# Start-up of the attention pipeline: load order and semaphores, the first batch's masked keys, norm of batch 1, early scores and projections, lane zeroing

A Trainium2 kernel in raw Bass, reviewed for correctness before it was run.

## The reference

~~~python
import numpy as np
import jax
import jax.numpy as jnp
def _softmax(x, axis=-1):
    return jax.nn.softmax(x, axis=axis)
def _gelu(x):
    return jax.nn.gelu(x, approximate=True)
def _silu(x):
    return jax.nn.silu(x)
def _sigmoid(x):
    return jax.nn.sigmoid(x)
def _layernorm(x, axis=-1, eps=1e-05):
    m = jnp.mean(x, axis=axis, keepdims=True)
    v = jnp.var(x, axis=axis, keepdims=True)
    return (x - m) / jnp.sqrt(v + eps)
def _scatter_add(tgt, idx, src, axis=0):
    return tgt.at[idx].add(src)
def _segment_sum(src, seg, n):
    return jax.ops.segment_sum(src, seg, n)
kernel_name = 'mk_adaln_d1_jaxref_r8_9ac680'
def setup_inputs(seed: int=0):
    np.random.seed(seed)
    _w = jnp.asarray
    def _L0_attn_setup():
        import jax, jax.numpy as jnp
        import numpy as np
        B, S, D = (1, 512, 128)
        H, W = (16, 64)
        HD = D // H
        key = jax.random.key(seed)
        k1, k2, k3 = jax.random.split(key, 3)
        x = jax.random.normal(k1, (B, S, D), dtype=jnp.float32)
        w_qkv = jax.random.normal(k2, (D, 3 * D), dtype=jnp.float32) * 0.02
        w_out = jax.random.normal(k3, (D, D), dtype=jnp.float32) * 0.02
        return {'x': x, 'w_qkv': w_qkv, 'w_out': w_out}
    _L0_attn_in = _L0_attn_setup()
    def _L0_ffn_setup():
        import jax, jax.numpy as jnp
        import numpy as np
        DIM = 128
        HID = 352
        E = 8
        TOPK = 2
        B, S = (4, 128)
        key = jax.random.key(seed)
        k_x, k_g, k1, k2, k3 = jax.random.split(key, 5)
        scale_d = 1.0 / np.sqrt(DIM)
        scale_h = 1.0 / np.sqrt(HID)
        return {'x': jax.random.normal(k_x, (B, S, DIM), dtype=jnp.float32), 'Wg': jax.random.normal(k_g, (E, DIM), dtype=jnp.float32) * scale_d, 'W1': jax.random.normal(k1, (E, HID, DIM), dtype=jnp.float32) * scale_d, 'W3': jax.random.normal(k3, (E, HID, DIM), dtype=jnp.float32) * scale_d, 'W2': jax.random.normal(k2, (E, DIM, HID), dtype=jnp.float32) * scale_h}
    _L0_ffn_in = _L0_ffn_setup()
    _L0_c = _w((lambda *s: np.random.randn(*s).astype(np.float32) * 0.05)(8, 128))
    _L0_wmod = _w((lambda *s: np.random.randn(*s).astype(np.float32) * 0.05)(128, 6 * 128) * 128 ** (-0.5))
    _d = {'L0_attn_x': _L0_attn_in['x'], 'L0_attn_w_qkv': _L0_attn_in['w_qkv'], 'L0_attn_w_out': _L0_attn_in['w_out'], 'L0_ffn_Wg': _L0_ffn_in['Wg'], 'L0_ffn_W1': _L0_ffn_in['W1'], 'L0_ffn_W3': _L0_ffn_in['W3'], 'L0_ffn_W2': _L0_ffn_in['W2'], 'L0_c': _L0_c, 'L0_wmod': _L0_wmod}
    _x0 = _d['L0_attn_x']
    _d['L0_attn_x'] = jax.random.normal(jax.random.fold_in(jax.random.key(seed), 1), (8, 256, 128), dtype=_x0.dtype)
    del _x0
    return _d
def reference(L0_attn_x, L0_attn_w_qkv, L0_attn_w_out, L0_ffn_Wg, L0_ffn_W1, L0_ffn_W3, L0_ffn_W2, L0_c, L0_wmod):
    def _L0_attn_ref(x, w_qkv, w_out):
        import jax, jax.numpy as jnp
        import numpy as np
        B, S, D = (1, 512, 128)
        H, W = (16, 64)
        HD = D // H
        b, s, d = x.shape
        qkv = x @ w_qkv
        q, k, v = jnp.split(qkv, 3, axis=-1)
        to_heads = lambda t: t.reshape(b, s, H, HD).transpose(0, 2, 1, 3)
        q, k, v = map(to_heads, (q, k, v))
        C = s // W
        qc = q.reshape(b, H, C, W, HD)
        kc = k.reshape(b, H, C, W, HD)
        vc = v.reshape(b, H, C, W, HD)
        zero = jnp.zeros_like(kc[:, :, :1])
        k_prev = jnp.concatenate([zero, kc[:, :, :-1]], axis=2)
        v_prev = jnp.concatenate([jnp.zeros_like(vc[:, :, :1]), vc[:, :, :-1]], axis=2)
        kcat = jnp.concatenate([k_prev, kc], axis=3)
        vcat = jnp.concatenate([v_prev, vc], axis=3)
        scores = jnp.einsum('bhcqd,bhckd->bhcqk', qc, kcat) / HD ** 0.5
        wq = jnp.arange(W)
        jk = jnp.arange(2 * W)
        ci = jnp.arange(C)
        causal = wq[:, None] + W >= jk[None, :]
        valid = ci[:, None, None] * W + jk[None, None, :] - W >= 0
        mask = causal[None] & valid
        scores = jnp.where(mask[None, None], scores, -jnp.inf)
        attn = jax.nn.softmax(scores, axis=-1)
        out = jnp.einsum('bhcqk,bhckd->bhcqd', attn, vcat)
        out = out.reshape(b, H, s, HD).transpose(0, 2, 1, 3).reshape(b, s, d)
        return out @ w_out
    def _L0_ffn_ref(x, Wg, W1, W3, W2):
        import jax, jax.numpy as jnp
        import numpy as np
        DIM = 128
        HID = 352
        E = 8
        TOPK = 2
        B, S = (4, 128)
        Bsz, Ssz, D = x.shape
        xt = x.reshape(Bsz * Ssz, D)
        scores = xt @ Wg.T
        top_vals, top_idx = jax.lax.top_k(scores, TOPK)
        weights = jax.nn.softmax(top_vals, axis=-1)
        h1 = jnp.einsum('td,ehd->teh', xt, W1)
        h3 = jnp.einsum('td,ehd->teh', xt, W3)
        expert_out = jnp.einsum('teh,edh->ted', jax.nn.silu(h1) * h3, W2)
        idx = top_idx[:, :, None]
        sel = jnp.take_along_axis(expert_out, idx, axis=1)
        out = jnp.sum(sel * weights[:, :, None], axis=1)
        return out.reshape(Bsz, Ssz, D)
    x = L0_attn_x
    mod = (_silu(L0_c) @ L0_wmod).reshape(L0_c.shape[0], 6, 1, -1)
    sa, ca, ga, sb, cb, gb = (mod[:, 0], mod[:, 1], mod[:, 2], mod[:, 3], mod[:, 4], mod[:, 5])
    ga = (2 * (ga >= 0) - 1) * jnp.maximum(jnp.abs(ga), 0.25)
    gb = (2 * (gb >= 0) - 1) * jnp.maximum(jnp.abs(gb), 0.25)
    h = _layernorm(x, axis=-1) * (1 + ca) + sa
    x = x + ga * _L0_attn_ref(h, L0_attn_w_qkv, L0_attn_w_out)
    h = _layernorm(x, axis=-1) * (1 + cb) + sb
    x = x + gb * _L0_ffn_ref(h, L0_ffn_Wg, L0_ffn_W1, L0_ffn_W3, L0_ffn_W2)
    return x
_drawn_inputs = setup_inputs
def setup_inputs(seed=0):
    import zlib
    import numpy as np
    out = dict(_drawn_inputs(seed))
    spreads = {}
    factors = {'L0_attn_w_qkv': 8.0, 'L0_attn_w_out': 8.0}
    for name, (base, spread) in spreads.items():
        noise = np.random.default_rng([zlib.crc32(name.encode()), seed]).standard_normal(out[name].shape)
        drawn = base * np.exp(spread * noise) if base else spread * noise
        out[name] = jnp.asarray(drawn.astype(out[name].dtype))
    for name, factor in factors.items():
        out[name] = (out[name] * factor).astype(out[name].dtype)
    return out
~~~

## The kernel before

This version passed the check below.

Parts that the change does not touch are left out, as marked.

~~~python
from contextlib import ExitStack
import concourse.bass as bass
from concourse import mybir
F32 = mybir.dt.float32
BF16 = mybir.dt.bfloat16
I32 = mybir.dt.int32
U32 = mybir.dt.uint32
ALU = mybir.AluOpType
ACT = mybir.ActivationFunctionType
AX_X = mybir.AxisListType.X
P = 128
B, S, D = 8, 256, 128
H, W = 16, 64
HD = D // H
E, TOPK, HID = 8, 2, 352
EPS = 1e-5
NT = B * S // P
TOKENS = B * S
REGION = TOKENS + P
N_ROWS = E * REGION + P
N_SLOTS = -(-(TOPK * TOKENS // P + E - 1) // 4) * 4
COUNTED = B - 3
N_EARLY = (COUNTED * TOPK * S - E * (P - 1)) // P
N_LATE = N_SLOTS - N_EARLY
PARTS = B
PART = NT // PARTS
POOL_PARTS = (0, 2, 4, 6)
PAY = D + 1
HIDP = 384
KT = HIDP // P
WE = 2 * HID + KT * D
LANE = 40
WIN = W + S
OUT_OF_RANGE = 1.0e6
MASKED = -1.0e30
G = 2 * B
RCOLS = 72
CF = {}
CR = {}
CB = {}
# ... lines 41 to 46 left out
N_CF = _columns(CF, [("ident", P), ("headmask", H), ("iota8", E), ("base8", E), ("tokid", 2 * NT),
                     ("padrow", PAY), ("half", NT)])
N_CR = _columns(CR, [("steps", E * NT), ("tri8", E * E), ("slot", N_LATE * E), ("region", E), ("fours", N_LATE // 4)])
N_CB = _columns(CB, [("ident", P), ("before", P), ("ones", P), ("region", E), ("late", 4 * W), ("none", 4 * W)])
CB_USED = CB["late"][0] + W
def build(nc, x, c_t, wqkv, wout, wmod, wg_t, we, cf, cr, cb, out):
    routed = nc.dram_tensor("routed", [N_ROWS, PAY], F32, kind="Internal").ap()
    ranked = nc.dram_tensor("ranked", [TOPK * TOKENS, D], F32, kind="Internal").ap()
    mod_rows = nc.dram_tensor("mod_rows", [B, 4 * D], F32, kind="Internal").ap()
    with ExitStack() as ctx:
        def sb(name, shape, dt=F32):
            return ctx.enter_context(nc.sbuf_tensor(name, shape, dt))
        def sem(name):
            return ctx.enter_context(nc.semaphore(name))
        pairs = [ctx.enter_context(nc.psum_tensor(f"pair{i}", [P, 1024], F32)) for i in range(4)]
        bank = [pairs[i // 2][:, (i % 2) * 512:(i % 2) * 512 + 512] for i in range(8)]
        X, Y, Z = pairs[0], pairs[1], pairs[2]
        Z0, Z1, M0, M1 = bank[4], bank[5], bank[6], bank[7]
        S_BANKS = (bank[0], bank[1], bank[2], bank[3])
        F_BANKS = (bank[0], bank[1], bank[4], bank[5])
        XT_BANK, H1_BANK, H3_BANK = bank[2], (bank[3], bank[0]), (bank[7], bank[1])
        GT_BANK, Y_BANK = (bank[5], bank[4]), bank[6]
# ... lines 69 to 160 left out
        def cb_(name):
            a, z = CB[name]
            return cb_sb[:, a:z]
        ident, ident_b, headmask = cf_("ident"), cb_("ident"), cf_("headmask")
        ones_b = cb_("ones")
        late = cb_sb[:, CB["late"][0]:CB["late"][0] + W]
# ... lines 167 to 172 left out
        def mod(b, which):
            return mod_bc[:, (b * 4 + which) * D:(b * 4 + which + 1) * D]
        def x_tile(t):
            return x_all[:, t, :]
        ld_c = sem("ld_c")
        ld_x0 = sem("ld_x0")
        ld_w = sem("ld_w")
        ld_m = sem("ld_m")
        ld_b = sem("ld_b")
        ld_o = sem("ld_o")
        ld_x = sem("ld_x")
        ld_e = sem("ld_e")
        mod_out = sem("mod_out")
# ... lines 186 to 188 left out
        mod_t_mm = sem("mod_t_mm")
        mod_t_ready = sem("mod_t_ready")
        mod_mm = sem("mod_mm")
        mod_done = sem("mod_done")
        zeroed = sem("zeroed")
        lanes_zeroed = sem("lanes_zeroed")
        quad_ready = sem("quad_ready")
        perm_ready = sem("perm_ready")
        s_done = sem("s_done")
# ... lines 198 to 209 left out
        rstd_ready = sem("rstd_ready")
        normed_ready = sem("normed_ready")
        nt_done = sem("nt_done")
        ht_ready = sem("ht_ready")
        qk_done = sem("qk_done")
        q_copied = sem("q_copied")
        k_copied = sem("k_copied")
        qm_ready = sem("qm_ready")
        km_pool = sem("km_pool")
        km_dve = sem("km_dve")
        v_done = sem("v_done")
        v_copied = sem("v_copied")
        rt_done = sem("rt_done")
        sums_inverted = sem("sums_inverted")
        on_ready = sem("on_ready")
        ont_done = sem("ont_done")
        ont_copied = sem("ont_copied")
# ... lines 227 to 283 left out
        def finish_part(eng, i):
            part = slice(PART * i, PART * i + PART)
            gb = mod(i, 3).unsqueeze(1).to_broadcast([P, PART, D])
            eng.tensor_tensor(fin_b[:, part, :], fin_b[:, part, :], gb, ALU.mult).then_inc(gated_part[i], 1)
            eng.wait_ge(gated_part[i], 1)
            eng.tensor_tensor(fin_b[:, part, :], fin_b[:, part, :], x_all[:, part, :], ALU.add).then_inc(part_done[i], 1)
        def late_fours(eng):
            eng.wait_ge(fours_ready, 1)
            return eng.value_load(table[0:1, 2 * N_SLOTS + E:2 * N_SLOTS + E + 1],
                                  min_val=(TOPK * TOKENS // P - N_EARLY) // 4, max_val=N_LATE // 4)
        WARM = (8, 5)
        def pad(eng, e, done):
            row = eng.value_load(table[0:1, 2 * N_SLOTS + e:2 * N_SLOTS + e + 1], min_val=0, max_val=N_ROWS - P)
            eng.dma_start(routed[bass.ds(row, P), :], cf_("padrow")).then_inc(done, 16)
        ACT_PADS = (5, 6, 7)
        STAGES = (("x", 2), ("h", 1), ("t", 0), ("y", -1))
        LOOPED = N_EARLY - 3
        STRAIGHT = LOOPED + 4
# ... lines 302 to 311 left out
                step(n * 4 + (LOOPED + r), (LOOPED + r) % 4, [c for c, d in STAGES if d < 3 - r], lambda at: None)
        def after(s, n):
            return not isinstance(s, int) or s >= n
        @block.sync
        def _(sp):
            xv = x.rearrange("b (a p) d -> p (b a) d", p=P)
            sp.dma_start(x_all[:, 0:2, :], xv[:, 0:2, :]).then_inc(ld_x0, 16)
            sp.dma_start(ct_sb[:, :], c_t).then_inc(ld_c, 16)
            sp.dma_start(wmod_sb[:, 0:2 * D], wmod[:, 0:2 * D]).then_inc(ld_c, 16)
            sp.dma_start(cf_sb[:, :], cf).then_inc(ld_x0, 16)
            sp.dma_start(wqkv_sb[:, :], wqkv).then_inc(ld_w, 16)
            sp.dma_start(wmod_sb[:, 2 * D:6 * D], wmod[:, 2 * D:6 * D]).then_inc(ld_m, 16)
            sp.dma_start(cb_sb[:, :], cb[:, 0:CB_USED]).then_inc(ld_b, 16)
            sp.dma_start(x_all[:, 2:NT, :], xv[:, 2:NT, :]).then_inc(ld_x, 16)
            wv = wout.rearrange("(j r e) n -> r j e n", j=4, r=2)
            for r in range(2):
                sp.dma_start(wout_sb[64 * r:64 * r + 64, :], wv[r]).then_inc(ld_o, 16)
            sp.dma_start(wg_sb[:, :], wg_t).then_inc(ld_o, 16)
            sp.dma_start(cr_sb[:, :], cr).then_inc(ld_o, 16)
            sp.wait_ge(mod_done, 1)
# ... lines 332 to 373 left out
        @block.tensor
        def _(pe):
            mm = pe.matmul
            def warm_up(n):
                for _ in range(n):
                    mm(bank[2], idle[:, 0:P], idle[:, :], start=True, stop=True)
            def norm_t(b):
                pe.wait_ge(normed_ready, b + 1)
                pe.transpose(M0[:, 0:P], normed[:, 0, :], ident)
                pe.transpose(M0[:, P:2 * P], normed[:, 1, :], ident).then_inc(nt_done, 1)
            def project_qk(b):
                pe.wait_ge(ht_ready, b + 1)
                mm(M0[:, 0:S], wqkv_sb[:, 0:D], h_t[:, W:WIN], start=True, stop=True)
                mm(M0[:, S:2 * S], wqkv_sb[:, D:2 * D], h_t[:, W:WIN], start=True, stop=True).then_inc(qk_done, 1)
            def project_v():
                for c in range(4):
                    last = mm(M1[:, c * P:(c + 1) * P], h_t[:, c * W:c * W + 2 * W], wqkv_sb[:, 2 * D:3 * D],
                              start=True, stop=True)
                last.then_inc(v_done, 1)
            def scores(g):
                b, pair = g // 2, g % 2
                par = b % 2
                if g >= 2:
                    pe.wait_ge(exp_x, g - 1)
                if g >= 1:
                    pe.wait_ge(max_y, g)
                for n in range(2):
                    for a in range(2):
                        for i in range(2):
                            sv = S_BANKS[2 * i + n].rearrange("p (s k) -> p s k", s=4)
                            mm(half(sv, a)[:, :, W:2 * W], half(ident_b, i)[:, 64 * i:64 * i + 64],
                               half(late, i).unsqueeze(1).to_broadcast([W, 4, W]), start=True, stop=False,
                               skip_group_check=True)
                if pair == 0:
                    pe.wait_ge(k_copied, b + 1)
                    pe.wait_ge(km_pool, b + 1)
                    if b == 0:
                        pe.wait_ge(km_dve, 1)
                for a in range(2):
                    c = 2 * pair + a
                    for j in range(4):
                        last = mm(half(S_BANKS[j], a), group(q_sb, j)[:, c * W:c * W + W],
                                  group(km[par], j)[:, :, c * W:c * W + 2 * W], start=False, stop=True,
                                  skip_group_check=True)
                last.then_inc(s_done, 1)
            def neg_max_t(g):
                pe.wait_ge(nd_ready, g + 1)
                for quad in range(4):
                    last = mm(M1[:, quad * P:quad * P + P], nd_high[:, quad, :, :, 1].rearrange("p j i -> p (j i)"), ident_b, start=True, stop=True)
                last.then_inc(t_done, 1)
            def scores_t(g):
                b, pair = g // 2, g % 2
                par = b % 2
                pe.wait_ge(negt_ready, g + 1)
# ... lines 428 to 495 left out
            GATE_AT, PREFIX_AT = 4 * RCOLS, 2 * P
            def gate(e, m):
                pe.wait_ge(h2t_copied, e + 1)
                for p in range(2):
                    at = GATE_AT + p * E
                    last = mm(m[:, at:at + E], h2_t[:, p, :], wg_sb[:, :], start=True, stop=True,
                              skip_group_check=True)
                last.then_inc(gate_done, 1)
            def prefix(e, m):
                pe.wait_ge(hot_ready, e + 1)
                for p in range(2):
                    at = m[:, PREFIX_AT + p * E:PREFIX_AT + (p + 1) * E]
                    mm(at, cb_("before"), hot_b[:, p, :], start=True, stop=False, skip_group_check=True)
                    if p:
                        mm(at, ones_b, hot_b[:, 0, :], start=False, stop=False, skip_group_check=True)
                    last = mm(at, ones_b, hot_sum[:, :], start=False, stop=True, skip_group_check=True)
                last.then_inc(prefix_done, 1)
            def count(m):
                mm(m[:, 0:E], ones_b, hot_sum[:, :], start=True, stop=True).then_inc(count_done, 1)
            def period0(b):
                if b < B:
                    scores(2 * b + 1)
                if b >= 2:
                    pe.wait_ge(exp_z, 2 * b)
                    h2_transpose(b - 2, Z1)
                if b + 1 < B:
                    project_qk(b + 1)
                if b >= 1:
                    pv(2 * b - 1)
                if b + 1 < B:
                    pe.wait_ge(negt_ready, 2 * b + 1)
                    project_v()
# ... lines 528 to 532 left out
                if b + 1 < B:
                    pe.wait_ge(k_copied, b + 2)
                if b >= 2:
                    pe.wait_ge(x2_ready, b - 1)
                    gate(b - 2, M0)
                if b >= 1:
                    output_t(b - 1)
                if b < B:
                    if b + 1 < B:
                        pe.wait_ge(v_copied, b + 2)
                    else:
                        pe.wait_ge(count_read, 1)
                    neg_max_t(2 * b + 1)
            def period1(b):
                if b + 1 < B:
                    scores(2 * b + 2)
                if b >= 1:
                    pe.wait_ge(exp_z, 2 * b + 1)
                    on_transpose(b - 1, Z1)
                pv(2 * b)
                if b >= 2:
                    pe.wait_ge(sc8_ready, b - 1)
                    prefix(b - 2, M0)
                if b >= 1:
                    out_project(b - 1, M0)
                scores_t(2 * b + 1)
                if b >= 1:
                    pe.wait_ge(x2_ready, b)
                if b >= 2:
                    pe.wait_ge(junk_ready, b - 1)
                if b + 2 < B:
                    norm_t(b + 2)
                if b + 1 < B:
                    neg_max_t(2 * b + 2)
            pe.wait_ge(idle_ready, 1)
            warm_up(WARM[0])
            pe.wait_ge(ld_c, 32)
            pe.wait_ge(silu_done, 1)
            mm(Z0[:, 0:B], wmod_sb[:, D:2 * D], silu_c[:, :], start=True, stop=True)
            mm(Z0[:, B:2 * B], wmod_sb[:, 0:D], silu_c[:, :], start=True, stop=True).then_inc(mod_t_mm, 1)
            warm_up(WARM[1])
            pe.wait_ge(ld_x0, 32)
            norm_t(0)
            pe.wait_ge(ld_m, 16)
            mm(Z1[0:B, :], silu_c[:, :], wmod_sb[:, 2 * D:6 * D], start=True, stop=True).then_inc(mod_mm, 1)
            pe.wait_ge(ld_w, 16)
            project_qk(0)
            project_v()
            pe.wait_ge(ld_b, 16)
            scores(0)
            norm_t(1)
            pe.wait_ge(v_copied, 1)
            neg_max_t(0)
            pe.wait_ge(mod_t_ready, 1)
            pe.wait_ge(mod_done, 1)
            pe.wait_ge(ld_o, 64)
            for b in range(B):
                period0(b)
                period1(b)
            pe.wait_ge(ld_e, 16)
# ... lines 593 to 597 left out
            def step(s, r, stages, aside):
                if "h" in stages:
                    n = (r + 1) % 2
                    pe.wait_ge(xt_copied, s + 2)
                    mm(H1_BANK[n][:, 0:HID], x_t[n][:, :], weights((r + 1) % 4, 0, HID), start=True,
                       stop=True).then_inc(h1_done, 1)
                    mm(H3_BANK[n][:, 0:HID], x_t[n][:, :], weights((r + 1) % 4, HID, HID), start=True,
# ... lines 605 to 612 left out
                if "x" in stages:
# ... lines 614 to 618 left out
                    aside("before x")
                    pe.transpose(XT_BANK[:, 0:P], xt_in[q][:, 0:D], ident).then_inc(xt_done, 1)
                if "y" in stages:
                    n = (r - 1) % 2
# ... lines 623 to 630 left out
            def aside(i, at):
# ... lines 632 to 641 left out
                if at == "before x":
                    if i == 0:
                        pe.wait_ge(max_y, G)
                    if i == 2:
                        pe.wait_ge(ont_copied, B)
# ... lines 647 to 664 left out
            def count_all(m):
                at = m[:, 0:E]
                mm(at, ones_b, hot_sum[:, :], start=True, stop=False, skip_group_check=True)
                mm(at, ones_b, hot_2[:, :], start=False, stop=True, skip_group_check=True).then_inc(count_done, 1)
            over_slots(pe, step, aside)
        @block.scalar
        def _(act):
            act.wait_ge(ld_c, 32)
            act.activation(silu_c[:, :], ct_sb[:, :], ACT.Silu).then_inc(silu_done, 1)
            act.activation(warm[:, :], ct_sb[:, 0:1], ACT.Exp)
            def modulate(b):
                act.wait_ge(nt_done, b + 1)
                if b >= 1:
                    act.wait_ge(v_done, b)
                act.activation(h_t[:, W:WIN], M0[:, 0:S], ACT.Identity, bias=mod_t[:, B + b:B + b + 1],
                               scale=mod_t[:, b:b + 1]).then_inc(ht_ready, 1)
            def copy_qk(b):
                k_to = k_sb[b % 2]
                act.wait_ge(qk_done, b + 1)
                if b >= 1:
                    act.wait_ge(qm_ready, b)
                act.activation(q_sb[:, :], M0[:, 0:S], ACT.Copy, scale=float(HD) ** -0.5).then_inc(q_copied, 1)
                act.copy(k_to[:, 0:W], M0[:, S:S + 1].to_broadcast([P, W]))
                act.copy(k_to[:, W:WIN], M0[:, S:2 * S]).then_inc(k_copied, 1)
            def copy_v(b):
                act.wait_ge(v_done, b + 1)
                act.copy(v_lane[b % 2][:, :, HD:2 * HD],
                         M1.rearrange("p (h e) -> p h e", e=HD)).then_inc(v_copied, 1)
            def exp_to(g, half):
                src, done = (X, exp_x) if half == 0 else (Z, exp_z)
                act.wait_ge(f_done, g + 1)
                act.activation(pt[:, 2 * half:2 * half + 2, :].rearrange("p j k -> p (j k)"), src[:, :],
                               ACT.Exp).then_inc(done, 1)
# ... lines 698 to 700 left out
            def copy_output(g):
                act.wait_ge(pv_done, g + 1)
                if g >= 2:
                    act.wait_ge(rt_done, g // 2)
                act.copy(o_sb[:, g % 2, :, :].rearrange("p r q -> p (r q)"), Z0[:, 0:2 * P]).then_inc(o_copied, 1)
            def copy_on_t(e, m):
                act.wait_ge(ont_done, e + 1)
# ... lines 708 to 727 left out
            def period1(b):
# ... lines 729 to 733 left out
                exp_to(2 * b + 1, 0)
                if b + 1 < B:
                    copy_neg_max(2 * b + 2)
                if b + 1 < B:
                    exp_to(2 * b + 1, 1)
                if b + 2 < B:
                    modulate(b + 2)
            act.wait_ge(mod_t_ready, 1)
            act.wait_ge(zeroed, 1)
            act.wait_ge(lanes_zeroed, 6)
            act.wait_ge(ld_x0, 32)
            modulate(0)
            copy_qk(0)
            copy_v(0)
            modulate(1)
            copy_neg_max(0)
            for b in range(B):
                period0(b)
                period1(b)
            def silu_h1(s, r):
                n = (r + 1) % 2
# ... lines 755 to 802 left out
        def _(dve):
# ... lines 804 to 811 left out
            for i in range(2):
                last = dve.memset(gated[i][:, HID:HIDP], 0.0)
            last.then_inc(zeroed, 1)
            def norm_stats(t, n):
                for i in range(t, t + n):
                    last = dve.bn_stats(stats[:, i, :], x_all[:, i, :])
# ... lines 818 to 821 left out
                dve.tensor_scalar(veps[:, t:t + n], mv[:, :].rearrange("p (t k) -> p t k", k=2)[:, t:t + n, 1],
                                  EPS, None, ALU.add).then_inc(var_ready, 1)
            def norm(b, group_n):
                dve.wait_ge(rstd_ready, group_n)
                if b >= 1:
                    dve.wait_ge(nt_done, b)
                for p in range(2):
                    t = b * 2 + p
                    last = dve.tensor_scalar(normed[:, p, :], x_tile(t), mv[:, 2 * t:2 * t + 1],
                                             rstd[:, t:t + 1], ALU.subtract, ALU.mult)
                last.then_inc(normed_ready, 1)
            def neg_max(g):
                dve.wait_ge(s_done, g + 1)
                if g >= 1:
                    dve.wait_ge(t_done, g)
                for half, (src, done) in enumerate(((X, max_x), (Y, max_y))):
                    dve.tensor_reduce(nd[:, :, 2 * half:2 * half + 2, 0].rearrange("p s j -> p j s"),
                                      src[:, :].rearrange("p (j s k) -> p j s k", j=2, s=4), AX_X, ALU.max,
                                      negate=True).then_inc(done, 1)
                dve.wait_ge(max_y, g + 1)
                dve.tensor_tensor(nd[:, :, :, 1], nd[:, :, :, 0], nd_high[:, :, :, 0, 1],
                                  ALU.subtract).then_inc(rest_ready, 1)
                dve.wait_ge(rest_ready, g + 1)
                dve.tensor_tensor(nd[:, :, :, 2], nd[:, :, :, 1], nd_high[:, :, :, 1, 1],
                                  ALU.subtract).then_inc(nd_ready, 1)
            def divide_output(e):
                dve.wait_ge(rt_done, e + 1)
# ... lines 849 to 851 left out
                dve.tensor_tensor(o_n[:, :, :].rearrange("p a (r g d) -> p (a r) g d", r=2, g=8),
                                  rv[:, :, 0:64].rearrange("p x (g d) -> p x g d", g=8),
                                  rden[:, :, :].unsqueeze(3).to_broadcast([P, 4, 8, HD]),
                                  ALU.mult).then_inc(on_ready, 1)
            def add_residual(e, m):
                dve.wait_ge(y_done, e + 1)
# ... lines 858 to 889 left out
            GATE_AT, PREFIX_AT = 4 * RCOLS, 2 * P
# ... lines 891 to 911 left out
            def place_rows(e, m):
                dve.wait_ge(prefix_done, e + 1)
                dve.tensor_tensor(junk[:, :, :, :], hot[:, :, :, :],
                                  m[:, PREFIX_AT:PREFIX_AT + 2 * E].rearrange("p (a e) -> p a e", a=2).unsqueeze(2)
                                  .to_broadcast([P, 2, TOPK, E]), ALU.mult).then_inc(junk_ready, 1)
            def choose_rows(e):
                dve.wait_ge(hot2_ready, e + 1)
# ... lines 919 to 926 left out
            def table_tiles(early):
                dve.wait_ge(count_read, 1 if early else 2)
                link(dve.scalar_tensor_tensor(out=n_e[:, :], in0=ends[:, :], scalar=float(P - 1) if early else 0.0,
                                              in1=cf_("base8", 1), op0=ALU.subtract, op1=ALU.subtract))
# ... lines 931 to 940 left out
            def table_passed(n):
                slots = cr_("slot").rearrange("p (s e) -> p s e", e=E)[:, 0:n, :]
                link(dve.tensor_tensor(ge[:, 0:n, :], slots, cum_e[:, :].unsqueeze(1).to_broadcast([1, n, E]), ALU.is_ge))
                dve.tensor_reduce(slot_e[:, 0:n], ge[:, 0:n, :], AX_X, ALU.add)
                link(dve.tensor_tensor(ge_t[:, 0:n, :], ge[:, 0:n, :], jump[:, :].unsqueeze(1).to_broadcast([1, n, E]),
                                       ALU.mult))
            def table_rows(n, first):
                link(dve.tensor_reduce(slot_t[:, 0:n], ge_t[:, 0:n, :], AX_X, ALU.add))
                dve.tensor_scalar(slot_e[:, 0:n], slot_e[:, 0:n], float(E - 1), None, ALU.min)
                slots = cr_("slot").rearrange("p (s e) -> p s e", e=E)[:, 0:n, 0]
                link(dve.scalar_tensor_tensor(out=slot_t[:, 0:n], in0=slot_t[:, 0:n], scalar=used[:, 0:1], in1=slots,
                                              op0=ALU.add, op1=ALU.add))
                dve.tensor_scalar(table[:, N_SLOTS + first:N_SLOTS + first + n], slot_e[:, 0:n], float(WE), None, ALU.mult)
                dve.tensor_scalar(table[:, first:first + n], slot_t[:, 0:n], float(E * REGION // P), float(P),
                                  ALU.min, ALU.mult).then_inc(table_ready, 1)
            def table_used():
                link(dve.tensor_scalar(taken[:, 1:], cum_e[:, :], float(N_EARLY), None, ALU.min))
                link(dve.tensor_tensor(used[:, 0:E], taken[:, 1:], taken[:, 0:E], ALU.subtract))
                link(dve.tensor_tensor(hop[:, :], used[:, 1:], used[:, 0:E], ALU.subtract))
                link(dve.tensor_tensor(hop[:, :], hop[:, :], cr_("region"), ALU.add))
            dve.wait_ge(ld_x0, 32)
            norm_stats(0, 2)
            dve.tensor_reduce(quadmask[:, :], headmask.rearrange("p (j s) -> p s j", s=4), AX_X,
                              ALU.add).then_inc(quad_ready, 1)
            dve.wait_ge(mod_t_mm, 1)
            dve.tensor_scalar(mod_t[:, 0:B], Z0[:, 0:B], 1.0, None, ALU.add)
            dve.tensor_copy(mod_t[:, B:2 * B], Z0[:, B:2 * B]).then_inc(mod_t_ready, 1)
            norm(0, 1)
            dve.wait_ge(mod_mm, 1)
            gates = Z1[0:B, :].rearrange("b (k d) -> b k d", k=4)[:, 0:4:3, :]
            mod_g = mod_s[:, :].rearrange("b (k d) -> b k d", k=4)[:, 0:4:3, :]
            dve.tensor_scalar(mod_s[:, D:2 * D], Z1[0:B, 2 * D:3 * D], 1.0, None, ALU.add)
            link(dve.tensor_scalar(mod_a[:, :, :], gates, -1.0, None, ALU.mult))
            dve.tensor_copy(mod_s[:, 2 * D:3 * D], Z1[0:B, D:2 * D])
            link(dve.tensor_tensor(mod_b[:, :, :], mod_a[:, :, :], gates, ALU.max))
            link(dve.tensor_scalar(mod_b[:, :, :], mod_b[:, :, :], 0.25, None, ALU.max))
            link(dve.tensor_scalar(mod_a[:, :, :], gates, 0.0, 2.0, ALU.is_ge, ALU.mult))
            dve.scalar_tensor_tensor(out=mod_g, in0=mod_a[:, :, :], scalar=-1.0, in1=mod_b[:, :, :], op0=ALU.add,
                                     op1=ALU.mult).then_inc(mod_done, 1)
            dve.wait_ge(quad_ready, 1)
            dve.wait_ge(k_copied, 1)
            dve.tensor_tensor(km[0][:, 2:4, :], k_sb[0][:, :].unsqueeze(1).to_broadcast([P, 2, WIN]),
                              quadmask[:, 2:4].unsqueeze(2).to_broadcast([P, 2, WIN]), ALU.mult).then_inc(km_dve, 1)
            dve.wait_ge(ld_x, 16)
            norm_stats(2, 2)
            norm(1, 2)
            dve.wait_ge(zeroed, 1)
            neg_max(0)
            dve.wait_ge(ld_b, 16)
            dve.tensor_copy(hot_sum[:, :], cb_("region"))
            dve.memset(taken[:, 0:1], 0.0)
            dve.memset(used[:, :], 0.0)
            dve.wait_ge(ld_o, 64)
            def period0(b):
                if b < B:
                    neg_max(2 * b + 1)
                if b == B - 1:
                    read_counts(M1, 1)
                if b >= 1:
                    divide_output(b - 1)
                if b >= 2:
                    choose_experts(b - 2, M0)
                if b == 0:
                    norm_stats(4, 4)
                if b == 1:
                    norm_stats(12, 4)
                if b + 2 < B:
                    norm(b + 2, 3 if b < 2 else 4 if b < 4 else 5)
            def period1(b):
                if b + 1 < B:
                    neg_max(2 * b + 2)
                if b == 0:
                    norm_stats(8, 4)
                    dve.wait_ge(mod_in, 16)
                if b == B - 1:
# ... lines 1016 to 1019 left out
                if b >= 1:
                    add_residual(b - 1, M0)
                if b >= 2:
                    place_rows(b - 2, M0)
                if b >= 1:
                    stats_2(b - 1)
# ... lines 1026 to 1037 left out
            def rank_weights():
                dve.wait_ge(ex_ready, 2)
                link(dve.tensor_scalar(exd[:, :], ex[:, :], 1.0, None, ALU.add))
                link(dve.reciprocal(w_hi[:, :], exd[:, :]))
                dve.tensor_tensor(w_lo[:, :], ex[:, :], w_hi[:, :], ALU.mult).then_inc(w_ready, 1)
            def aside(i, at):
                if i == 1 and at == "c":
# ... lines 1045 to 1085 left out
            def step(s, r, stages, aside):
                aside("a")
                if "h" in stages:
# ... lines 1089 to 1093 left out
                    dve.tensor_tensor(gated[n][:, 0:HID], H3_BANK[n][:, 0:HID], act1[n][:, :],
                                      ALU.mult).then_inc(gated_ready, 1)
                aside("b")
                if "h" in stages:
# ... lines 1098 to 1110 left out
            for i in range(PARTS):
                dve.wait_ge(weighted, i + 1)
                for t in range(PART * i, PART * (i + 1)):
                    last = dve.scalar_tensor_tensor(out=fin_b[:, t, :], in0=fin_y[:, t, 0, :], scalar=w_hi[:, t:t + 1],
                                                    in1=fin_b[:, t, :], op0=ALU.mult, op1=ALU.add)
                last.then_inc(summed, 1)
                if i not in POOL_PARTS:
                    dve.wait_ge(summed, i + 1)
                    finish_part(dve, i)
        @block.gpsimd
        def _(pool):
            slots = counter(pool, "slots")
            for v in v_lane:
                pool.memset(v[:, :, :].rearrange("p h e -> p (h e)"), 0.0).then_inc(lanes_zeroed, 1)
            pool.wait_ge(lanes_zeroed, 2)
            for v in v_lane:
                pool.memset(v[:, :, 3 * HD:4 * HD], 1.0).then_inc(lanes_zeroed, 1)
            pool.wait_ge(lanes_zeroed, 4)
            for v in v_lane:
                pool.memset(v[0:W, 0:H, 3 * HD:4 * HD], 0.0).then_inc(lanes_zeroed, 1)
            pool.wait_ge(lanes_zeroed, 6)
            def inv_std(count, t, n):
                pool.wait_ge(var_ready, count)
                pool.tensor_tensor(rstd[:, t:t + n], veps[:, t:t + n], cf_("half")[:, 0:n], ALU.pow).then_inc(rstd_ready, 1)
            def inv_std2(e):
                pool.wait_ge(var2_ready, e + 1)
                pool.tensor_tensor(rstd2[:, :], veps2[:, :], cf_("half")[:, 0:2], ALU.pow).then_inc(rstd2_ready, 1)
            def gate_wout(b):
                if b >= 1:
                    pool.wait_ge(y_done, b)
                pool.tensor_tensor(wout_g[:, :], wout_sb[:, :], mod(b, 0), ALU.mult).then_inc(woutg_ready, 1)
            def mask_q(b):
                pool.wait_ge(q_copied, b + 1)
                if b >= 2:
                    pool.wait_ge(f_done, 2 * b - 2)
                pool.tensor_tensor(qm[b % 2][:, :, :], q_sb[:, :].unsqueeze(1).to_broadcast([P, 4, S]),
                                   quadmask[:, :].unsqueeze(2).to_broadcast([P, 4, S]),
                                   ALU.mult).then_inc(qm_ready, 1)
            def mask_k(b, quads):
                pool.wait_ge(k_copied, b + 1)
                if b >= 2:
                    pool.wait_ge(s_done, 2 * b - 2)
                pool.tensor_tensor(km[b % 2][:, 0:quads, :], k_sb[b % 2][:, :].unsqueeze(1).to_broadcast([P, quads, WIN]),
                                   quadmask[:, 0:quads].unsqueeze(2).to_broadcast([P, quads, WIN]),
                                   ALU.mult).then_inc(km_pool, 1)
            def rows_chosen(e):
                pool.wait_ge(rows_ready, e + 1)
                pool.wait_ge(pay_ready, e + 1)
            def scatter_tile(e, p):
                for k in range(TOPK):
                    at = bass.IndirectOffsetOnAxis(ap=row_u[e % 2][:, 2 * p + k:2 * p + k + 1], axis=0)
                    pool.indirect_dma_start(routed[:, :], at, pay[e % 2][:, p, k, :], None).then_inc(scattered[e % 2], 16)
            pool.wait_ge(ld_x0, 32)
            inv_std(1, 0, 2)
            block4 = ident.rearrange("p (j k d) -> p j k d", j=4, k=4)
            pool.tensor_copy(perm_o[:, 0:64].rearrange("p (j k d) -> p j k d", j=4, k=2), block4[:, :, 0:2, :])
            pool.tensor_copy(perm_o[:, 64:RCOLS].rearrange("p (j k) -> p j k", j=4),
                             block4[:, :, 2:4, 0]).then_inc(perm_ready, 1)
            pool.wait_ge(quad_ready, 1)
            mask_k(0, 2)
            mask_q(0)
            inv_std(2, 2, 2)
            pool.wait_ge(ld_o, 64)
            for p in range(2):
                pool.dma_start(routed[E * REGION + p * W:E * REGION + (p + 1) * W, :],
                               cf_("padrow", W)).then_inc(scattered[p], 16)
            inv_std(3, 4, 4)
            for b in range(B):
                if b + 1 < B:
                    mask_k(b + 1, 4)
                if b >= 3:
                    pool.wait_ge(pv_done, 2 * b)
                    scatter_tile(b - 3, 1)
                if b + 1 < B:
                    mask_q(b + 1)
                if b == 0:
                    inv_std(4, 8, 4)
                    pool.wait_ge(mod_in, 16)
                if b == 1:
                    inv_std(5, 12, 4)
                if b >= 1:
                    inv_std2(b - 1)
                if b >= 2:
                    rows_chosen(b - 2)
                    scatter_tile(b - 2, 0)
                gate_wout(b)
            pool.wait_ge(pv_done, G)
            scatter_tile(B - 3, 1)
            inv_std2(B - 1)
            def store(s, q):
                pool.reg_add(slots, slots, 1)
                pool.wait_ge(ld_x0, 32)
                pool.wait_ge(ye_copied, slots)
                pool.wait_ge(ix_ready, slots)
                pool.indirect_dma_start(ranked[:, :], bass.IndirectOffsetOnAxis(ap=ix_u[q][:, 0:1], axis=0),
                                        y_sb[q][:, :], None, bounds_check=TOPK * TOKENS - 1,
                                        oob_is_err=False).then_inc(y_out[q], 16)
            rows_chosen(B - 2)
# ... lines 1209 to 1225 left out
def constants():
# ... lines 1227 to 1239 left out
    put("steps", np.tile(np.arange(NT) * P, E))
# ... lines 1241 to 1248 left out
    put("region", np.tile(np.arange(E) * (REGION // P), (P, 1)))
# ... lines 1250 to 1254 left out
def kernel(L0_attn_x, L0_attn_w_qkv, L0_attn_w_out, L0_ffn_Wg, L0_ffn_W1, L0_ffn_W3, L0_ffn_W2, L0_c, L0_wmod):
# ... lines 1256 to 1270 left out
    args = {k: nc.dram_tensor(k, w.shape, mybir.dt.from_np(w.dtype), kind="ExternalInput").ap()
            for k, w in arrays.items()}
    out = nc.dram_tensor("out", [B, S, D], F32, kind="ExternalOutput").ap()
# ... lines 1274 to 1277 left out
~~~

## The change

The change shortens the time before the attention pipeline runs steadily. The first DMA now carries four token tiles and the constants get their own semaphore, so both early batches are normalised from one statistics pass. Batch 0's key projection is also written to a spare PSUM bank, from which VectorE builds all four masked-key groups directly. Batch 1's transposes go to that same bank, and its q/k projection and the second score group move ahead of the loop. Lane zeroing is split per buffer and spread over GpSimd's idle time, and a few extra warm-up matmuls keep TensorE busy.

~~~diff
--- before.py
+++ after.py
@@ -175,8 +175,9 @@
         def x_tile(t):
             return x_all[:, t, :]
         ld_c = sem("ld_c")
         ld_x0 = sem("ld_x0")
+        ld_f = sem("ld_f")
         ld_w = sem("ld_w")
         ld_m = sem("ld_m")
         ld_b = sem("ld_b")
         ld_o = sem("ld_o")
@@ -216,8 +217,9 @@
         k_copied = sem("k_copied")
         qm_ready = sem("qm_ready")
         km_pool = sem("km_pool")
         km_dve = sem("km_dve")
+        kz_done = sem("kz_done")
         v_done = sem("v_done")
         v_copied = sem("v_copied")
         rt_done = sem("rt_done")
         sums_inverted = sem("sums_inverted")
@@ -290,9 +292,9 @@
         def late_fours(eng):
             eng.wait_ge(fours_ready, 1)
             return eng.value_load(table[0:1, 2 * N_SLOTS + E:2 * N_SLOTS + E + 1],
                                   min_val=(TOPK * TOKENS // P - N_EARLY) // 4, max_val=N_LATE // 4)
-        WARM = (8, 5)
+        WARM = (8, 2, 1, 3)
         def pad(eng, e, done):
             row = eng.value_load(table[0:1, 2 * N_SLOTS + e:2 * N_SLOTS + e + 1], min_val=0, max_val=N_ROWS - P)
             eng.dma_start(routed[bass.ds(row, P), :], cf_("padrow")).then_inc(done, 16)
         ACT_PADS = (5, 6, 7)
@@ -314,16 +316,16 @@
             return not isinstance(s, int) or s >= n
         @block.sync
         def _(sp):
             xv = x.rearrange("b (a p) d -> p (b a) d", p=P)
-            sp.dma_start(x_all[:, 0:2, :], xv[:, 0:2, :]).then_inc(ld_x0, 16)
+            sp.dma_start(x_all[:, 0:4, :], xv[:, 0:4, :]).then_inc(ld_x0, 16)
             sp.dma_start(ct_sb[:, :], c_t).then_inc(ld_c, 16)
             sp.dma_start(wmod_sb[:, 0:2 * D], wmod[:, 0:2 * D]).then_inc(ld_c, 16)
-            sp.dma_start(cf_sb[:, :], cf).then_inc(ld_x0, 16)
+            sp.dma_start(cf_sb[:, :], cf).then_inc(ld_f, 16)
+            sp.dma_start(wmod_sb[:, 2 * D:6 * D], wmod[:, 2 * D:6 * D]).then_inc(ld_m, 16)
             sp.dma_start(wqkv_sb[:, :], wqkv).then_inc(ld_w, 16)
-            sp.dma_start(wmod_sb[:, 2 * D:6 * D], wmod[:, 2 * D:6 * D]).then_inc(ld_m, 16)
             sp.dma_start(cb_sb[:, :], cb[:, 0:CB_USED]).then_inc(ld_b, 16)
-            sp.dma_start(x_all[:, 2:NT, :], xv[:, 2:NT, :]).then_inc(ld_x, 16)
+            sp.dma_start(x_all[:, 4:NT, :], xv[:, 4:NT, :]).then_inc(ld_x, 16)
             wv = wout.rearrange("(j r e) n -> r j e n", j=4, r=2)
             for r in range(2):
                 sp.dma_start(wout_sb[64 * r:64 * r + 64, :], wv[r]).then_inc(ld_o, 16)
             sp.dma_start(wg_sb[:, :], wg_t).then_inc(ld_o, 16)
@@ -376,12 +378,12 @@
             mm = pe.matmul
             def warm_up(n):
                 for _ in range(n):
                     mm(bank[2], idle[:, 0:P], idle[:, :], start=True, stop=True)
-            def norm_t(b):
+            def norm_t(b, m):
                 pe.wait_ge(normed_ready, b + 1)
-                pe.transpose(M0[:, 0:P], normed[:, 0, :], ident)
-                pe.transpose(M0[:, P:2 * P], normed[:, 1, :], ident).then_inc(nt_done, 1)
+                pe.transpose(m[:, 0:P], normed[:, 0, :], ident)
+                pe.transpose(m[:, P:2 * P], normed[:, 1, :], ident).then_inc(nt_done, 1)
             def project_qk(b):
                 pe.wait_ge(ht_ready, b + 1)
                 mm(M0[:, 0:S], wqkv_sb[:, 0:D], h_t[:, W:WIN], start=True, stop=True)
                 mm(M0[:, S:2 * S], wqkv_sb[:, D:2 * D], h_t[:, W:WIN], start=True, stop=True).then_inc(qk_done, 1)
@@ -403,13 +405,14 @@
                             sv = S_BANKS[2 * i + n].rearrange("p (s k) -> p s k", s=4)
                             mm(half(sv, a)[:, :, W:2 * W], half(ident_b, i)[:, 64 * i:64 * i + 64],
                                half(late, i).unsqueeze(1).to_broadcast([W, 4, W]), start=True, stop=False,
                                skip_group_check=True)
-                if pair == 0:
+                if g == 0:
+                    pe.wait_ge(q_copied, 1)
+                    pe.wait_ge(km_dve, 1)
+                elif pair == 0:
                     pe.wait_ge(k_copied, b + 1)
-                    pe.wait_ge(km_pool, b + 1)
-                    if b == 0:
-                        pe.wait_ge(km_dve, 1)
+                    pe.wait_ge(km_pool, b)
                 for a in range(2):
                     c = 2 * pair + a
                     for j in range(4):
                         last = mm(half(S_BANKS[j], a), group(q_sb, j)[:, c * W:c * W + W],
@@ -512,14 +515,14 @@
                 last.then_inc(prefix_done, 1)
             def count(m):
                 mm(m[:, 0:E], ones_b, hot_sum[:, :], start=True, stop=True).then_inc(count_done, 1)
             def period0(b):
-                if b < B:
+                if 1 <= b < B:
                     scores(2 * b + 1)
                 if b >= 2:
                     pe.wait_ge(exp_z, 2 * b)
                     h2_transpose(b - 2, Z1)
-                if b + 1 < B:
+                if 1 <= b < B - 1:
                     project_qk(b + 1)
                 if b >= 1:
                     pv(2 * b - 1)
                 if b + 1 < B:
@@ -543,8 +546,11 @@
                     else:
                         pe.wait_ge(count_read, 1)
                     neg_max_t(2 * b + 1)
             def period1(b):
+                if b == 0:
+                    pe.wait_ge(max_y, 2)
+                    warm_up(WARM[3])
                 if b + 1 < B:
                     scores(2 * b + 2)
                 if b >= 1:
                     pe.wait_ge(exp_z, 2 * b + 1)
@@ -560,9 +566,9 @@
                     pe.wait_ge(x2_ready, b)
                 if b >= 2:
                     pe.wait_ge(junk_ready, b - 1)
                 if b + 2 < B:
-                    norm_t(b + 2)
+                    norm_t(b + 2, M0)
                 if b + 1 < B:
                     neg_max_t(2 * b + 2)
             pe.wait_ge(idle_ready, 1)
             warm_up(WARM[0])
@@ -570,21 +576,27 @@
             pe.wait_ge(silu_done, 1)
             mm(Z0[:, 0:B], wmod_sb[:, D:2 * D], silu_c[:, :], start=True, stop=True)
             mm(Z0[:, B:2 * B], wmod_sb[:, 0:D], silu_c[:, :], start=True, stop=True).then_inc(mod_t_mm, 1)
             warm_up(WARM[1])
-            pe.wait_ge(ld_x0, 32)
-            norm_t(0)
             pe.wait_ge(ld_m, 16)
             mm(Z1[0:B, :], silu_c[:, :], wmod_sb[:, 2 * D:6 * D], start=True, stop=True).then_inc(mod_mm, 1)
+            pe.wait_ge(ld_f, 16)
+            norm_t(0, M0)
+            warm_up(WARM[2])
             pe.wait_ge(ld_w, 16)
+            pe.wait_ge(ht_ready, 1)
+            pe.wait_ge(mod_t_ready, 1)
+            mm(Z0[:, 0:S], wqkv_sb[:, D:2 * D], h_t[:, W:WIN], start=True, stop=True).then_inc(kz_done, 1)
             project_qk(0)
             project_v()
             pe.wait_ge(ld_b, 16)
             scores(0)
-            norm_t(1)
+            norm_t(1, Z0)
+            pe.wait_ge(k_copied, 1)
+            project_qk(1)
+            scores(1)
             pe.wait_ge(v_copied, 1)
             neg_max_t(0)
-            pe.wait_ge(mod_t_ready, 1)
             pe.wait_ge(mod_done, 1)
             pe.wait_ge(ld_o, 64)
             for b in range(B):
                 period0(b)
@@ -671,24 +683,27 @@
         def _(act):
             act.wait_ge(ld_c, 32)
             act.activation(silu_c[:, :], ct_sb[:, :], ACT.Silu).then_inc(silu_done, 1)
             act.activation(warm[:, :], ct_sb[:, 0:1], ACT.Exp)
-            def modulate(b):
+            def modulate(b, m):
                 act.wait_ge(nt_done, b + 1)
                 if b >= 1:
                     act.wait_ge(v_done, b)
-                act.activation(h_t[:, W:WIN], M0[:, 0:S], ACT.Identity, bias=mod_t[:, B + b:B + b + 1],
+                act.activation(h_t[:, W:WIN], m[:, 0:S], ACT.Identity, bias=mod_t[:, B + b:B + b + 1],
                                scale=mod_t[:, b:b + 1]).then_inc(ht_ready, 1)
             def copy_qk(b):
                 k_to = k_sb[b % 2]
                 act.wait_ge(qk_done, b + 1)
                 if b >= 1:
                     act.wait_ge(qm_ready, b)
+                    act.wait_ge(s_done, 2 * b)
                 act.activation(q_sb[:, :], M0[:, 0:S], ACT.Copy, scale=float(HD) ** -0.5).then_inc(q_copied, 1)
                 act.copy(k_to[:, 0:W], M0[:, S:S + 1].to_broadcast([P, W]))
                 act.copy(k_to[:, W:WIN], M0[:, S:2 * S]).then_inc(k_copied, 1)
             def copy_v(b):
                 act.wait_ge(v_done, b + 1)
+                if b < 2:
+                    act.wait_ge(lanes_zeroed, 3 * b + 3)
                 act.copy(v_lane[b % 2][:, :, HD:2 * HD],
                          M1.rearrange("p (h e) -> p h e", e=HD)).then_inc(v_copied, 1)
             def exp_to(g, half):
                 src, done = (X, exp_x) if half == 0 else (Z, exp_z)
@@ -736,17 +751,16 @@
                     copy_neg_max(2 * b + 2)
                 if b + 1 < B:
                     exp_to(2 * b + 1, 1)
                 if b + 2 < B:
-                    modulate(b + 2)
+                    modulate(b + 2, M0)
             act.wait_ge(mod_t_ready, 1)
             act.wait_ge(zeroed, 1)
-            act.wait_ge(lanes_zeroed, 6)
-            act.wait_ge(ld_x0, 32)
-            modulate(0)
+            act.wait_ge(ld_f, 16)
+            modulate(0, M0)
             copy_qk(0)
             copy_v(0)
-            modulate(1)
+            modulate(1, Z0)
             copy_neg_max(0)
             for b in range(B):
                 period0(b)
                 period1(b)
@@ -957,10 +971,11 @@
                 link(dve.tensor_scalar(taken[:, 1:], cum_e[:, :], float(N_EARLY), None, ALU.min))
                 link(dve.tensor_tensor(used[:, 0:E], taken[:, 1:], taken[:, 0:E], ALU.subtract))
                 link(dve.tensor_tensor(hop[:, :], used[:, 1:], used[:, 0:E], ALU.subtract))
                 link(dve.tensor_tensor(hop[:, :], hop[:, :], cr_("region"), ALU.add))
-            dve.wait_ge(ld_x0, 32)
-            norm_stats(0, 2)
+            dve.wait_ge(ld_x0, 16)
+            norm_stats(0, 4)
+            dve.wait_ge(ld_f, 16)
             dve.tensor_reduce(quadmask[:, :], headmask.rearrange("p (j s) -> p s j", s=4), AX_X,
                               ALU.add).then_inc(quad_ready, 1)
             dve.wait_ge(mod_t_mm, 1)
             dve.tensor_scalar(mod_t[:, 0:B], Z0[:, 0:B], 1.0, None, ALU.add)
@@ -970,28 +985,29 @@
             gates = Z1[0:B, :].rearrange("b (k d) -> b k d", k=4)[:, 0:4:3, :]
             mod_g = mod_s[:, :].rearrange("b (k d) -> b k d", k=4)[:, 0:4:3, :]
             dve.tensor_scalar(mod_s[:, D:2 * D], Z1[0:B, 2 * D:3 * D], 1.0, None, ALU.add)
             link(dve.tensor_scalar(mod_a[:, :, :], gates, -1.0, None, ALU.mult))
+            norm(1, 1)
             dve.tensor_copy(mod_s[:, 2 * D:3 * D], Z1[0:B, D:2 * D])
             link(dve.tensor_tensor(mod_b[:, :, :], mod_a[:, :, :], gates, ALU.max))
+            dve.wait_ge(quad_ready, 1)
+            dve.wait_ge(kz_done, 1)
+            dve.tensor_tensor(km[0][:, :, 0:W], Z0[:, 0:1].unsqueeze(1).to_broadcast([P, 4, W]),
+                              quadmask[:, :].unsqueeze(2).to_broadcast([P, 4, W]), ALU.mult)
+            dve.tensor_tensor(km[0][:, :, W:WIN], Z0[:, 0:S].unsqueeze(1).to_broadcast([P, 4, S]),
+                              quadmask[:, :].unsqueeze(2).to_broadcast([P, 4, S]), ALU.mult).then_inc(km_dve, 1)
+            dve.wait_ge(zeroed, 1)
+            neg_max(0)
             link(dve.tensor_scalar(mod_b[:, :, :], mod_b[:, :, :], 0.25, None, ALU.max))
             link(dve.tensor_scalar(mod_a[:, :, :], gates, 0.0, 2.0, ALU.is_ge, ALU.mult))
             dve.scalar_tensor_tensor(out=mod_g, in0=mod_a[:, :, :], scalar=-1.0, in1=mod_b[:, :, :], op0=ALU.add,
                                      op1=ALU.mult).then_inc(mod_done, 1)
-            dve.wait_ge(quad_ready, 1)
-            dve.wait_ge(k_copied, 1)
-            dve.tensor_tensor(km[0][:, 2:4, :], k_sb[0][:, :].unsqueeze(1).to_broadcast([P, 2, WIN]),
-                              quadmask[:, 2:4].unsqueeze(2).to_broadcast([P, 2, WIN]), ALU.mult).then_inc(km_dve, 1)
-            dve.wait_ge(ld_x, 16)
-            norm_stats(2, 2)
-            norm(1, 2)
-            dve.wait_ge(zeroed, 1)
-            neg_max(0)
             dve.wait_ge(ld_b, 16)
             dve.tensor_copy(hot_sum[:, :], cb_("region"))
             dve.memset(taken[:, 0:1], 0.0)
             dve.memset(used[:, :], 0.0)
             dve.wait_ge(ld_o, 64)
+            dve.wait_ge(ld_x, 16)
             def period0(b):
                 if b < B:
                     neg_max(2 * b + 1)
                 if b == B - 1:
@@ -1004,9 +1020,9 @@
                     norm_stats(4, 4)
                 if b == 1:
                     norm_stats(12, 4)
                 if b + 2 < B:
-                    norm(b + 2, 3 if b < 2 else 4 if b < 4 else 5)
+                    norm(b + 2, 2 if b < 2 else 3 if b < 4 else 4)
             def period1(b):
                 if b + 1 < B:
                     neg_max(2 * b + 2)
                 if b == 0:
@@ -1119,17 +1135,15 @@
                     finish_part(dve, i)
         @block.gpsimd
         def _(pool):
             slots = counter(pool, "slots")
-            for v in v_lane:
+            def zero_lanes(i):
+                v = v_lane[i]
                 pool.memset(v[:, :, :].rearrange("p h e -> p (h e)"), 0.0).then_inc(lanes_zeroed, 1)
-            pool.wait_ge(lanes_zeroed, 2)
-            for v in v_lane:
+                pool.wait_ge(lanes_zeroed, 3 * i + 1)
                 pool.memset(v[:, :, 3 * HD:4 * HD], 1.0).then_inc(lanes_zeroed, 1)
-            pool.wait_ge(lanes_zeroed, 4)
-            for v in v_lane:
+                pool.wait_ge(lanes_zeroed, 3 * i + 2)
                 pool.memset(v[0:W, 0:H, 3 * HD:4 * HD], 0.0).then_inc(lanes_zeroed, 1)
-            pool.wait_ge(lanes_zeroed, 6)
             def inv_std(count, t, n):
                 pool.wait_ge(var_ready, count)
                 pool.tensor_tensor(rstd[:, t:t + n], veps[:, t:t + n], cf_("half")[:, 0:n], ALU.pow).then_inc(rstd_ready, 1)
             def inv_std2(e):
@@ -1145,50 +1159,53 @@
                     pool.wait_ge(f_done, 2 * b - 2)
                 pool.tensor_tensor(qm[b % 2][:, :, :], q_sb[:, :].unsqueeze(1).to_broadcast([P, 4, S]),
                                    quadmask[:, :].unsqueeze(2).to_broadcast([P, 4, S]),
                                    ALU.mult).then_inc(qm_ready, 1)
-            def mask_k(b, quads):
+            def mask_k(b):
                 pool.wait_ge(k_copied, b + 1)
+                if b == 1:
+                    pool.wait_ge(nd_ready, 2)
                 if b >= 2:
                     pool.wait_ge(s_done, 2 * b - 2)
-                pool.tensor_tensor(km[b % 2][:, 0:quads, :], k_sb[b % 2][:, :].unsqueeze(1).to_broadcast([P, quads, WIN]),
-                                   quadmask[:, 0:quads].unsqueeze(2).to_broadcast([P, quads, WIN]),
+                pool.tensor_tensor(km[b % 2][:, :, :], k_sb[b % 2][:, :].unsqueeze(1).to_broadcast([P, 4, WIN]),
+                                   quadmask[:, :].unsqueeze(2).to_broadcast([P, 4, WIN]),
                                    ALU.mult).then_inc(km_pool, 1)
             def rows_chosen(e):
                 pool.wait_ge(rows_ready, e + 1)
                 pool.wait_ge(pay_ready, e + 1)
             def scatter_tile(e, p):
                 for k in range(TOPK):
                     at = bass.IndirectOffsetOnAxis(ap=row_u[e % 2][:, 2 * p + k:2 * p + k + 1], axis=0)
                     pool.indirect_dma_start(routed[:, :], at, pay[e % 2][:, p, k, :], None).then_inc(scattered[e % 2], 16)
-            pool.wait_ge(ld_x0, 32)
-            inv_std(1, 0, 2)
+            zero_lanes(0)
+            pool.wait_ge(ld_f, 16)
+            inv_std(1, 0, 4)
             block4 = ident.rearrange("p (j k d) -> p j k d", j=4, k=4)
             pool.tensor_copy(perm_o[:, 0:64].rearrange("p (j k d) -> p j k d", j=4, k=2), block4[:, :, 0:2, :])
             pool.tensor_copy(perm_o[:, 64:RCOLS].rearrange("p (j k) -> p j k", j=4),
                              block4[:, :, 2:4, 0]).then_inc(perm_ready, 1)
             pool.wait_ge(quad_ready, 1)
-            mask_k(0, 2)
+            pool.wait_ge(normed_ready, 2)
+            zero_lanes(1)
             mask_q(0)
-            inv_std(2, 2, 2)
             pool.wait_ge(ld_o, 64)
             for p in range(2):
                 pool.dma_start(routed[E * REGION + p * W:E * REGION + (p + 1) * W, :],
                                cf_("padrow", W)).then_inc(scattered[p], 16)
-            inv_std(3, 4, 4)
             for b in range(B):
                 if b + 1 < B:
-                    mask_k(b + 1, 4)
+                    mask_k(b + 1)
                 if b >= 3:
                     pool.wait_ge(pv_done, 2 * b)
                     scatter_tile(b - 3, 1)
                 if b + 1 < B:
                     mask_q(b + 1)
                 if b == 0:
-                    inv_std(4, 8, 4)
+                    inv_std(2, 4, 4)
+                    inv_std(3, 8, 4)
                     pool.wait_ge(mod_in, 16)
                 if b == 1:
-                    inv_std(5, 12, 4)
+                    inv_std(4, 12, 4)
                 if b >= 1:
                     inv_std2(b - 1)
                 if b >= 2:
                     rows_chosen(b - 2)
@@ -1198,9 +1215,9 @@
             scatter_tile(B - 3, 1)
             inv_std2(B - 1)
             def store(s, q):
                 pool.reg_add(slots, slots, 1)
-                pool.wait_ge(ld_x0, 32)
+                pool.wait_ge(ld_f, 16)
                 pool.wait_ge(ye_copied, slots)
                 pool.wait_ge(ix_ready, slots)
                 pool.indirect_dma_start(ranked[:, :], bass.IndirectOffsetOnAxis(ap=ix_u[q][:, 0:1], axis=0),
                                         y_sb[q][:, :], None, bounds_check=TOPK * TOKENS - 1,
~~~

## The check

The check is the build for the chip, then a run in the instruction-level simulator with its race detector on. The run must end, and the outputs must be finite and agree with the reference within bounds. The ways it can end:

A. it passes
B. a data race: two accesses to the same memory (SBUF, PSUM or DRAM) that nothing orders, a PSUM bank conflict among them
C. a semaphore race: a wait that different increments can meet, or an increment or clear that is not ordered with a wait and can change what the wait sees
D. deadlock or hang: instructions wait on each other for ever, whether the build finds the cycle, the simulator stops, or the run times out
E. NaN or inf turns up in an output or on the way
F. wrong values: finite, but they differ from the reference by more than the check allows
G. a read of memory that was never written or still holds another tile's data, or an access out of bounds
H. the build refuses the kernel: no space, an operand or instruction that the hardware rules do not allow, or a check of the builder such as low-precision accumulation
I. the chip stops the program with an error

## The review, before the run

**Z0 (bank 4), the most reused bank.**
- The `mod_t` matmuls write it, and DVE reads it up to `mod_t_ready`. PE waits `mod_t_ready, 1` before the `kz_done` matmul.
- DVE reads Z0 after `kz_done, 1` and signals `km_dve` on the second multiply.
- `scores(0)` waits `km_dve, 1`, and `norm_t(1, Z0)` follows it on PE.
- ACT reads Z0 in `modulate(1, Z0)` after `nt_done` 2. `project_qk(1)` waits `ht_ready` 2, so `scores_t(0)`, the next writer through `F_BANKS`, comes after that read.

**Z1 (bank 5).** DVE still reads `gates` after `neg_max(0)`. PE writes bank 5 next in `scores_t(0)`, behind `pe.wait_ge(mod_done, 1)`. PE traffic during those reads goes to banks 0–4, 6 and 7.

**M0 and M1.**
- `project_qk(1)` overwrites M0 after `k_copied, 1`, so `copy_qk(0)` is finished.
- `norm_t(2, M0)` follows `pe.wait_ge(k_copied, b + 2)` in `period0(0)`.
- `neg_max_t(0)` writes M1 after `v_copied, 1`.

**q_sb.** This is the real hazard of the reorder, because `project_qk(1)` now precedes `scores(1)`. `qk_done` 2 therefore no longer implies that `scores(1)` has read `q_sb`. The added `act.wait_ge(s_done, 2 * b)` asks for 2 at b=1, which is exactly `scores(0)` and `scores(1)`. For b≥2 it asks for `scores(2b-1)`, which PE issues before `project_qk(b)`.

**h_t and normed.** `modulate(1)` waits `v_done` 1, after the kz, q/k and v matmuls. `norm(1, 1)` waits `nt_done` 1.

**km and k_sb.**
- `mask_k(0)` is gone, so `mask_k(1)` makes `km_pool` 1, and `scores(2)` waits `km_pool, b` = 1.
- `mask_k(2)` overwrites `km[0]` after `s_done` 2.
- PE waits `k_copied, 1` explicitly before `scores_t(0)` can need `k_sb[0]`.
- Contents match: Z0 holds the same product as `M0[:, S:2*S]`, and column 0 fills the first W keys as in `copy_qk`.

**X, Y and the extra warm-up.** `scores(1)` waits `max_y` 1. The warm-up in `period1(0)` writes bank 2 after `max_y` 2, when `neg_max(1)` has read Y, and `scores(2)` follows in PE order.

**Counts.**
- `var_ready`/`rstd_ready`: groups (0,4), (4,4), (8,4), (12,4) give 1 to 4. `norm(b + 2, 2 if b < 2 else 3 if b < 4 else 4)` maps tiles 4–7, 8–11 and 12–15 correctly.
- `lanes_zeroed`: 3 for lane 0 and 6 for lane 1, matching `3 * b + 3`. GpSimd alone increments it, in order.
- `ld_x0` now reaches only 16. Every shown wait for 32 is changed, including the one in `store`. Tiles 4 and up are covered by DVE's `ld_x` wait before the loop.

**Deadlock.**
- Pool's `normed_ready, 2` needs `norm(1)`, which needs `nt_done` 1 and `rstd_ready` 1. Pool produced the latter earlier.
- `mask_k(1)` waits `nd_ready` 2. That needs `scores(1)` and `neg_max_t(0)`, hence `v_copied` 1 and `lanes_zeroed` 3, both reachable.
- `norm(2, 2)` waits for `inv_std(2, 4, 4)`, behind `mask_k(1)` and `mask_q(1)`. These need `neg_max(1)`, which precedes it on DVE, and `copy_qk(1)`. The latter needs only `qm_ready` 1, `qk_done` 2 and `s_done` 2.
- `inv_std(3, 8, 4)` waits for `norm_stats(8, 4)`, behind `neg_max(2)`, which needs `km_pool` 1, already posted.
- `mod_done` is later, but nothing before it on DVE needs it.

**Operands.** The new DVE multiplies take one PSUM and one SBUF input in three dimensions, which the Trainium skill's PSUM page allows (at most one PSUM tensor input). The kz output is 256 fp32 columns, within one bank.

**Numerics.** The first batch's key values are unchanged apart from skipping a copy. They feed only the maximum that stabilises the softmax.

**Least trust.** The omitted lines: a leftover `ld_x0, 32` wait would hang, and an `idle` buffer sharing storage with later data would race with the `period1(0)` warm-up. Nothing shown suggests either.

A 85%, B 5%, C 1%, D 4%, E 1%, F 2%, G 1%, H 1%, I 0%.

Forecast: A.

## The result

The version passed the check. It also gave the right result on a Trainium2 chip.

## Why

The check passed and the chip gave the right result. No run with a part left out is shown, so each slip named below is derived from the code and is not run.

**q_sb under the new order.** PE now issues `project_qk(1)` before `scores(1)`, so `qk_done` 2 no longer implies that `scores(1)` has read `q_sb`. The other wait in `copy_qk(1)`, `qm_ready` 1, needs only `mask_q(0)`. The line `act.wait_ge(s_done, 2 * b)` states the order directly: at b=1 it asks for 2, the score groups 0 and 1. A second chain may already give it at b=1: PE issues `neg_max_t(0)` after `scores(1)`, and ScalarE runs `copy_neg_max(0)`, which presumably waits for its `t_done`, before its loop. The body of `copy_neg_max` and the call of `copy_qk(1)` are left out, so the printed code does not show whether the pass depends on the added line. For b≥2, `scores(2b-1)` already precedes `project_qk(b)` on PE.

**Bank 4 (Z0).** It holds in turn the `mod_t` products, the extra key projection and batch 1's transposes.
- `pe.wait_ge(mod_t_ready, 1)` stands before the key projection. `ht_ready` 1 also implies it, because ScalarE waits for `mod_t_ready` before `modulate(0)`.
- `pe.wait_ge(km_dve, 1)` inside `scores(0)` keeps `norm_t(1, Z0)` off the bank while VectorE reads it. That wait now guards the bank as well as `km[0]`. Moving it past `norm_t(1, Z0)` would let PE write a bank under a VectorE read.

**The km_pool count.** With `mask_k(0)` gone, `mask_k(1)` raises `km_pool` to 1 and `scores(2)` asks for `km_pool, b` = 1. Had `b + 1` stayed, PE would stop at `scores(2)` in `period1(0)`, waiting for `mask_k(2)`. That needs `k_copied` 3, hence `project_qk(2)`, which PE reaches only in `period0(1)`, later in its own order. That is a deadlock.

**Norm groups.** Four statistics groups replace five, and `2 if b < 2 else 3 if b < 4 else 4` follows them. With the old 3, VectorE would wait in `norm(2, ...)` in `period0(0)` for a result that depends on `norm_stats(8, 4)`, which stands later, in its `period1(0)`.

**Lane counts.** `copy_v(0)` takes `lanes_zeroed` 3 to mean that lane 0 is complete. The first memset of lane 1 cannot fill that count early. It stands behind `pool.wait_ge(normed_ready, 2)`, which needs `rstd_ready` 1, posted by an `inv_std` that follows lane 0's memsets in GpSimd's order.

**Load semaphores.** The x tiles and the constants used to share `ld_x0`, and the full 32 was awaited. VectorE now starts on the tiles alone, so `cf` needed its own `ld_f`. The Trainium skill's DMA page (Bandwidth & Descriptors) says that an intermediate value of a semaphore shared by two DMAs in flight does not tell which bytes landed. Waiting for 16 on a still shared `ld_x0` would have had that fault.

**The warm-up in period1(0).** It writes bank 2 after `max_y` 2. `neg_max_t(1)` at the end of `period0(0)` already waits for `nd_ready` 2, which comes after `max_y` 2 on VectorE, so this place is ordered twice. The warm-up sets accumulation bits, but the mask matmuls in `scores(2)` use `start=True` on both halves of each score bank. That clears the bits of the bank in the written quadrants, so no warm-up sum leaks into the scores.

**Not settled.** The bodies of `scores_t`, `copy_neg_max` and ScalarE's `period0`, and the sizes and dtypes of the buffers, lie in left-out lines. The pass covers them as a whole, without showing which line there matters. No timing is shown.

## On a chip

The Trainium skill's PSUM page says that data and bits persist from one kernel to the next. Here one run on a Trainium2 chip is reported right, which answers the question for that run only.

## The review in hindsight

The forecast was right. A central step was the `q_sb` paragraph: it saw that moving `project_qk(1)` ahead of `scores(1)` removes an implied order, and matched the new `act.wait_ge(s_done, 2 * b)` to it with b=1 worked out. It did not look at the possible second chain through `neg_max_t(0)` and `copy_neg_max(0)`. The walk through Z0's successive users and the recount of `km_pool` and the norm groups closed the next risks.

Some steps were thinner than they read. "They feed only the maximum that stabilises the softmax" was stated as fact, although the body of `scores_t` is left out; the printed code only makes it likely. The warm-up in `period1(0)` was checked for bank access but not for the accumulation bits it sets; the `start=True` mask matmuls in `scores` close that point.

## What to carry to other kernels

When work moves earlier on one engine, list each order that the old position gave for free, and look for the wait or chain that now gives it, as `s_done` states it here for `q_sb`. When a producer is dropped or groups are merged, recount every wait on its semaphore, because an old count can wait for work that stands later in the waiter's own order. When part of a load is to be awaited early while the rest is in flight, give it its own semaphore, since a partial count on one shared by DMAs in flight does not tell which bytes landed.
